# A change to a kernel

A Trainium2 kernel in raw Bass. Each change is traced through the code before it is run; then its result is given, and at the end why.

## The inputs

From the reference program:

~~~python
kernel_name = 'mk_xattn_ffn_d2_seqx_r8_2e4a65'
~~~

The reference program's inputs, by name, type and shape:

~~~text
x: float32 [16, 128, 128]
ctx_768: float32 [16, 128, 96]
L0_xattn_wq: float32 [128, 128]
L0_xattn_bq: float32 [128]
L0_xattn_wk: float32 [96, 128]
L0_xattn_bk: float32 [128]
L0_xattn_wv: float32 [96, 128]
L0_xattn_bv: float32 [128]
L0_xattn_wo: float32 [128, 128]
L0_xattn_bo: float32 [128]
L0_ffn_gate_w: float32 [8, 128]
L0_ffn_We: float32 [8, 128, 128]
L1_xattn_Wq: float32 [128, 1024]
L1_xattn_Wk: float32 [96, 1024]
L1_xattn_Wv: float32 [96, 1024]
L1_xattn_Wo: float32 [1024, 128]
L1_xattn_bo: float32 [128]
L1_xattn_q_down: float32 [128, 32]
L1_xattn_q_up: float32 [32, 1024]
L1_xattn_q_alpha: float32 [1]
L1_xattn_k_down: float32 [96, 32]
L1_xattn_k_up: float32 [32, 1024]
L1_xattn_k_alpha: float32 [1]
L1_xattn_v_down: float32 [96, 32]
L1_xattn_v_up: float32 [32, 1024]
L1_xattn_v_alpha: float32 [1]
L1_xattn_o_down: float32 [1024, 32]
L1_xattn_o_up: float32 [32, 128]
L1_xattn_o_alpha: float32 [1]
L1_xattn_Wk_ipa: float32 [96, 1024]
L1_xattn_Wv_ipa: float32 [96, 1024]
L1_ffn_router_w1: float32 [128, 128]
L1_ffn_router_w2: float32 [128, 16]
L1_ffn_w1: float32 [16, 128, 256]
L1_ffn_w2: float32 [16, 128, 256]
L1_ffn_w3: float32 [16, 256, 128]
~~~

## The kernel

This version passes the check below. Parts that the changes do not touch are left out, as marked.

~~~python
from contextlib import ExitStack
import concourse.bass as bass
from concourse import mybir
F32 = mybir.dt.float32
BF16 = mybir.dt.bfloat16
I32 = mybir.dt.int32
ALU = mybir.AluOpType
ACT = mybir.ActivationFunctionType
X = mybir.AxisListType.X
B, S, D = 16, 128, 128
C = 96
H = 16
D0 = D // H
D1 = 64
ID = H * D1
RANK = 32
IPA = 4
# ... lines 18 to 23 left out
CH = 4
NCH = H // CH
BANK = 512
def named(make, prefix, names):
    return type(prefix, (), {name: make(f"{prefix}_{name}") for name in names.split()})
def after(eng, sem, value):
    if not isinstance(value, int) or value >= 1:
        eng.wait_ge(sem, value)
def there(b):
    return not isinstance(b, int) or 0 <= b < B
def there_expert(e):
    return not isinstance(e, int) or e < E1
def pipelined(eng, body, before_last=None):
    for b in (-1, 0, 1):
        body(b, b % 2)
    with eng.Fori(0, (B - 4) // 4) as i:
        for k in range(4):
            body(i * 4 + (k + 2), k % 2)
    for b in (B - 2, B - 1, B):
        if b == B - 1 and before_last:
            before_last()
        body(b, b % 2)
def build_program(nc, T, out):
    with ExitStack() as ctx:
        def sb(name, shape, dt=F32):
# ... lines 49 to 60 stand in the diff
        ident_bf = sb("ident_bf", [128, 128], BF16)
        pick = sb("pick", [H, H, 128], BF16)
        minus_half = sb("minus_half", [128, B])
        x_all = sb("x_all", [128, B, D])
        ctx_all = sb("ctx_all", [128, B, C])
        stats = sb("stats", [128, B, 6])
        mv = sb("mv", [128, B, 2])
        veps = sb("veps", [128, B])
        rstd = sb("rstd", [128, B, 1])
# ... lines 70 to 89 left out
        early = Arena("early", 15872)
        late = Arena("late", 11776)
        wide = Arena("wide", 8192)
        ctx_in = sb("ctx_in", [128, 2, 128])
        xn = sb("xn", [128, 2, D])
        xT = sb("xT", [128, 2, 128])
        cT = sb("cT", [128, 2, 128])
        qT = sb("qT", [128, 2, 128])
        q_bf = sb("q_bf", [128, 2, 128], BF16)
# ... lines 99 to 111 stand in the diff
        pT = sb("pT", [128, 2, CH, 128])
        rsum = sb("rsum", [128, 2, H])
        o = wide.take([128, 2, ID])
        oT = wide.take([128, 2, 8, 128])
        attn1_slots = late.at
        wq0 = early.take([D, D])
        wk0 = early.take([C, D])
# ... lines 119 to 126 stand in the diff
        lower = sb("lower", [128, E0, E0])
        ys = early.take([128, 2, E0, D])
        ysum = sb("ysum", [128, 2, D])
        attn0_end, early.at = early.at, 0
        xn0 = early.take([128, B, D])
        xT0 = early.take([128, B, 128])
        lg = early.take([128, B, E0])
        beat = early.take([128, B, E0, E0])
        tie = early.take([128, B, E0, E0])
        nbeat = early.take([128, B, E0])
        top0 = early.take([128, B])
        ew = early.take([128, B, E0])
# ... lines 139 to 143 left out
        early.at = attn0_end
# ... lines 145 to 155 left out
        ipa_pT = sb("ipa_pT", [H * IPA + 1, 2, 128])
# ... lines 157 to 160 left out
        ext = late.take([C + RANK, 2, C])
# ... lines 162 to 187 left out
        xT4, hT4 = (kT[:, n, :, :].rearrange("p (n k) t -> p n k t", n=4) for n in range(2))
        oh = kT
# ... lines 190 to 193 left out
        ex_sum = sb("ex_sum", [128, 2, 1])
        top = sb("top", [128, 2, CAP])
        top_at = sb("top_at", [128, 2, CAP], mybir.dt.uint32)
        top_at_f = sb("top_at_f", [128, 2, CAP])
        slot_at = sb("slot_at", [128, B, EG])
# ... lines 199 to 210 stand in the diff
                            "smax maxed negT negT_sb score exp pv rsum o oTr0 oTr1 oT_sb proj x_new stats "
                            "ipa_score ipa_step ipa_sub ipa_exp ipa_p ipa_turn ipa_pT")
        R = named(sem, "r", "wide count xn tr xT hid h logit step ex turned slot")
        G = named(sem, "g", "xn row turned oh got xg")
        X1 = named(sem, "x", "w0 w1 w2 w3 gv silu h eo eo_act eo_dve")
        w_in = (X1.w0, X1.w1, X1.w2, X1.w3)
        Y = named(sem, "y", "sum x_new stored")
        turn_bank = [bank[n] for n in (0, 3, 4, 7)]
        def down_rows(n):
            return slice(0, RANK) if n == 0 else slice(C, C + RANK)
# ... lines 221 to 223 left out
        def engines_meet(eng, n):
            eng.drain().then_inc(phase_end, 1)
            eng.wait_ge(phase_end, 5 * n)
        def act_exp(act, Z, keys, width, b, j):
            act.wait_ge(Z.score, b * NCH + j + 1)
            after(act, Z.pv, b * NCH + j - 1)
            act.activation(pT[0:keys, j % 2, :, :], blocks(SCB[j % 2], keys), ACT.Exp,
                           scale=float(width) ** -0.5).then_inc(Z.exp, 1)
        def dve_max(dve, Z, f, j, column, keys):
            dve.wait_ge(Z.smax, f * NCH + j + 1)
            after(dve, Z.negT, f)
            dve.tensor_reduce(negmax[:, column:column + CH], blocks(MAXB)[:, :, 0:keys], X, ALU.max,
                              negate=True).then_inc(Z.maxed, 1)
        def dve_negmaxT(dve, Z, f, uf, to):
            dve.wait_ge(Z.negT, f + 1)
            dve.tensor_copy(negmaxT[0:H, uf, :], to[0:H, 0:128]).then_inc(Z.negT_sb, 1)
        def dve_xn(dve, Z, b, u):
            dve.tensor_scalar(xn[:, u, :], x_all[:, b, :], mv[:, b, 0:1], rstd[:, b, :],
                              ALU.subtract, ALU.mult).then_inc(Z.xn, 1)
        def dve_residual(dve, Z, t, add):
            dve.tensor_tensor(x_all[:, t, :], add, x_all[:, t, :], ALU.add).then_inc(Z.x_new, 1)
# ... lines 245 to 264 stand in the diff
        def experts(eng, first, body):
            first(0, 0, 0)
            with eng.Fori(0, EG - 1) as i:
                for q in range(4):
# ... lines 269 to 273 left out
        def eo_got(q, half, n):
            return bank[4 + 2 * (q % 2) + half][32 * n:32 * n + 32, 0:2 * D].rearrange("p (k d) -> p k d", k=2)
        def eo_rows(g, q, half, n):
            return eo_all[32 * q:32 * q + 32, :, :, :].rearrange("p (h k n) g d -> p h n g k d", h=2, k=2)[:, half, n, g, :, :]
        @block.sync
        def _(sp):
            def load(first, end, x_done, ctx_done):
# ... lines 281 to 296 stand in the diff
                sp.dma_start(w[0:rows, :], T["L1_xattn_" + name]).then_inc(got.attn1, 16)
            sp.dma_start(wo1[:, :, :], T["L1_xattn_Wo"].rearrange("(c p) n -> p c n", p=128)).then_inc(got.attn1, 16)
            sp.dma_start(ipa_v[H * IPA:H * IPA + 1, :, :], T["L1_xattn_bo"].rearrange("(a b n) -> a b n", a=1, b=1)
                         .broadcast_to((1, B, D))).then_inc(got.attn1, 16)
            for n, name in enumerate("qkvo"):
                sp.dma_start(alpha[:, n:n + 1], T[f"L1_xattn_{name}_alpha"].rearrange("(a n) -> a n", a=1)
                             .broadcast_to((128, 1))).then_inc(got.attn1, 16)
            for n, (name, rows) in enumerate((("q", D), ("k", C), ("v", C))):
                sp.dma_start(down[0:rows, n, :], T[f"L1_xattn_{name}_down"]).then_inc(got.attn1, 16)
                sp.dma_start((up_q[:, :], wk1[C:C + RANK, :], wv1[C:C + RANK, :])[n], T[f"L1_xattn_{name}_up"])\
                    .then_inc(got.attn1, 16)
            sp.dma_start(down_o[:, :, :], T["L1_xattn_o_down"].rearrange("(c p) r -> p c r", p=128)).then_inc(got.attn1, 16)
            sp.dma_start(up_o[:, :], T["L1_xattn_o_up"]).then_inc(got.attn1, 16)
            sp.dma_start(ctx_ipa[:, :], T["ctx_768"][:, ORG:S, :].rearrange("b j c -> b j c")).then_inc(got.attn1, 16)
            sp.dma_start(wki[:, :], T["L1_xattn_Wk_ipa"]).then_inc(got.attn1, 16)
            sp.dma_start(wvi[:, :], T["L1_xattn_Wv_ipa"]).then_inc(got.attn1, 16)
# ... lines 313 to 341 left out
        def _(pool):
            pool.memset(minus_half[:, :], -0.5).then_inc(made.consts, 1)
            pool.memset(ident[:, :], 0.0).then_inc(made.ident, 1)
            pool.memset(ident_bf[:, :], 0.0).then_inc(made.ident, 1)
            pool.wait_ge(made.ident, 2)
            for m in (ident, ident_bf):
                pool.affine_select(out=m[:, :], in_=m[:, :], compare_op=ALU.not_equal, fill=1.0, base=0,
                                   pattern=[[-1, 128]], channel_multiplier=1).then_inc(made.ident, 1)
            pool.memset(hmask[:, :], 1.0).then_inc(made.hmask, 1)
            for base, way in ((0, 1), (D0 - 1, -1)):
                pool.wait_ge(made.hmask, 1 if way == 1 else 2)
                pool.affine_select(out=hmask[:, :], in_=hmask[:, :], compare_op=ALU.is_ge, fill=0.0, base=base,
                                   pattern=[[-D0 * way, H]], channel_multiplier=way).then_inc(made.hmask, 1)
            pool.memset(negmax[:, :], 0.0).then_inc(made.consts, 1)
            pool.tensor_copy(ext[:, :, :], ident[:, 0:C].unsqueeze(1).broadcast_to((128, 2, C))).then_inc(made.ext, 1)
            def rstds(n, first, end):
                pool.wait_ge(ln.veps, 2 * n - 1 if first == 0 else 2 * n)
# ... lines 359 to 388 stand in the diff
            pool.memset(ipa_kT, 0.0).then_inc(W.zeros, 1)
            pool.memset(ipa_vT, 0.0).then_inc(W.zeros, 1)
            pool.memset(lower[:, :, :], 1.0).then_inc(F.lower, 1)
            pool.wait_ge(F.lower, 1)
# ... lines 393 to 395 left out
            pool.memset(mT[C:128, :, :], 0.0).then_inc(made.pad, 1)
            pool.wait_ge(made.pad, 2)
            pool.wait_ge(W.made, 19)
            pool.memset(v1[:, :, :, D1:D1 + 1], 1.0)
            rstds(3, 0, B - 2)
            rstds(3, B - 2, B)
            engines_meet(pool, 2)
            def body(b, u):
                f, uf = b + 1, 1 - u
                if isinstance(b, int) and b == -1:
                    pool_ctx(pool, Z, 0, 0)
                    pool_ctx(pool, Z, 1, 1)
                if there(b + 2) and not (isinstance(b, int) and b == -1):
                    pool_ctx(pool, Z, b + 2, u)
# ... lines 410 to 416 left out
            pool.tensor_copy(rw2_wide[:, :].rearrange("p (b n) -> p b n", b=8)[:, :, 0:E1],
                             rw2[:, :].unsqueeze(1).broadcast_to((D, 8, E1))).then_inc(R.wide, 1)
            rstds(4, 0, B - 2)
            rstds(4, B - 2, B)
            engines_meet(pool, 3)
            def body(b, u):
                pool.wait_ge(R.tr, 4)
                after(pool, G.got, b - 1)
                pool.tensor_copy(xn[:, u, :], xn_all[:, b, :]).then_inc(G.xn, 1)
            body(0, 0)
            body(1, 1)
            with pool.Fori(0, B // 2 - 1) as i:
                body(i * 2 + 2, 0)
                body(i * 2 + 3, 1)
            engines_meet(pool, 4)
# ... lines 432 to 439 stand in the diff
                    dve.bn_aggr(mv[:, b, :], stats[:, b, :]).then_inc(ln.mv, 1)
                dve.wait_ge(ln.mv, (n - 1) * B + end)
                dve.tensor_scalar(veps[:, first:end], mv[:, first:end, 1], EPS, None, ALU.add).then_inc(ln.veps, 1)
            def first_statistics(first, end, loaded):
                dve.wait_ge(loaded, 16)
# ... lines 445 to 505 stand in the diff
            dve.tensor_copy(gateT[:, :], TB[:, 0:E0]).then_inc(F.gateT, 1)
            dve.wait_ge(F.lower, 2)
            normalize(xn0, B - 2, B, 4, F.xn)
            steps = 0
            def step(ins):
                nonlocal steps
                steps += 1
                ins.then_inc(F.step, 1)
# ... lines 514 to 516 left out
            step(dve.tensor_copy(lg[:, :, :], PB[0][:, 0:B * E0].rearrange("p (b e) -> p b e", b=B)))
# ... lines 518 to 532 left out
            def body(b, u):
                t, half = b - 1, E0 // 2
# ... lines 535 to 562 left out
            def norm(b, u, j):
                dve.wait_ge(Z.pv, b * NCH + j + 1)
                got_o = OB[j % 2][:, 0:CH * (D1 + 1)].rearrange("p (h d) -> p h d", h=CH)
                sums = rsum[:, u, CH * j:CH * j + CH]
                dve.reciprocal(sums, got_o[:, :, D1]).then_inc(Z.rsum, 1)
                dve.wait_ge(Z.rsum, b * NCH + j + 1)
                dve.tensor_tensor(o[:, u, CH * D1 * j:CH * D1 * (j + 1)].rearrange("p (h d) -> p h d", h=CH),
                                  got_o[:, :, 0:D1], sums.unsqueeze(2).broadcast_to((128, CH, D1)), ALU.mult)\
                    .then_inc(Z.o, 1)
# ... lines 572 to 687 left out
            def body(b, u):
                after(dve, G.turned, b - 1)
                for g in range(EG):
                    ins = dve.tensor_scalar(oh_bf[:, u, g, :], count[:, :], slot_at[:, b, g:g + 1], None, ALU.is_equal)
                ins.then_inc(G.row, 1)
# ... lines 693 to 703 left out
            def body(e, g, q):
                if there_expert(e + 1):
                    gated(e + 1, g, q + 1)
                for k in range(EG):
                    dve.tensor_scalar(ohw[:, e, k, :], count[:, :], slot_at[:, e, k:k + 1],
                                      slot_w[:, e, k:k + 1], ALU.is_equal, ALU.mult)
                dve.wait_ge(X1.eo, e + 1)
                for n in range(4):
                    ins = dve.tensor_copy(eo_rows(g, q, 1, n), eo_got(q, 1, n))
                ins.then_inc(X1.eo_dve, 1)
# ... lines 714 to 716 left out
            with dve.Fori(0, B // 2) as i:
                for u in range(2):
                    b = i * 2 + u
                    dve.wait_ge(Y.sum, b + 1)
                    dve.tensor_tensor(x_all[:, b, :], bank[u][:, 0:D], x_all[:, b, :], ALU.add).then_inc(Y.x_new, 1)
        @block.scalar
# ... lines 723 to 756 stand in the diff
                act.activation(xT0[:, 4 * n:4 * n + 4, :], blocks(turn_bank[n]), ACT.Copy).then_inc(F.xT, 1)
            act.wait_ge(F.step, 3)
            act.activation(ew[:, :, :], ew[:, :, :], ACT.Exp).then_inc(F.ex, 1)
            act.wait_ge(got.attn1, 16 * 20)
            act.activation(alpha[:, :], alpha[:, :], ACT.Copy, scale=1.0 / RANK).then_inc(W.alpha, 1)
            act.wait_ge(W.alpha, 1)
            act.wait_ge(W.turned, 3)
            act.wait_ge(made.ext, 1)
            for n, to in enumerate((downT[:, 0, :], ext[C:C + RANK, 0, :], ext[C:C + RANK, 1, :])):
                rows = down_rows(n)
                act.activation(to, blocks(PB[1])[rows, n, 0:(D, C, C)[n]], ACT.Copy, scale=alpha[rows, n:n + 1])\
                    .then_inc(W.downT, 1)
            for n in range(2):
                act.activation(downT[:, 1 + 4 * n:5 + 4 * n, :], blocks(SCB[n], RANK), ACT.Copy,
                               scale=alpha[0:RANK, 3:4]).then_inc(W.downT, 1)
# ... lines 772 to 808 left out
            for b in range(B):
                act.wait_ge(F.y, b + 1)
                after(act, F.ysum, b - 1)
                for e in range(E0 // 2):
                    act.activation(ys[:, b % 2, e, :], blocks((SCB, OB)[b % 2][0])[:, e, :], ACT.Copy,
                                   scale=ffn_w[:, b, e:e + 1]).then_inc(F.ys0, 1)
# ... lines 815 to 866 left out
            def body(b, u):
                t = b - 1
                if there(b):
                    act.wait_ge(G.turned, b + 1)
                    after(act, G.got, b - 1)
                    act.activation(oh[:, u, 0:4, 0:128], blocks(bank[u]), ACT.Copy).then_inc(G.oh, 1)
                if there(t):
                    act.wait_ge(G.got, t + 1)
                    act.activation(xgT[:, t, :, :], bank[2 + (1 - u)][:, :].rearrange("p (e s) -> p e s", e=E1), ACT.Copy)\
                        .then_inc(G.xg, 1)
# ... lines 877 to 884 left out
            def silus(e, g, q):
                for c in range(2):
                    act.wait_ge(X1.gv, 2 * e + c + 1)
                    after(act, X1.h, 2 * e + c - 1)
                    act.activation(sg[:, c, :], bank[2 * c][:, :], ACT.Silu).then_inc(X1.silu, 1)
            def body(e, g, q):
                if there_expert(e + 1):
                    silus(e + 1, g, q + 1)
                act.wait_ge(X1.eo, e + 1)
                for n in range(4):
                    ins = act.activation(eo_rows(g, q, 0, n), eo_got(q, 0, n), ACT.Copy)
                ins.then_inc(X1.eo_act, 1)
            act.drain().then_inc(X1.eo_act, 2)
            experts(act, silus, body)
            engines_meet(act, 5)
        @block.tensor
# ... lines 901 to 990 stand in the diff
            def logits(n):
                pe.wait_ge(F.xT, n + 1)
                for b in range(4 * n, 4 * n + 4):
                    mm = pe.matmul(PB[0][:, E0 * b:E0 * b + E0], xT0[:, b, :], gateT[:, :], start=True, stop=True)
                mm.then_inc(F.logit, 1)
            for n in range(4):
                pe.wait_ge(F.xn, 4 * n + 4)
# ... lines 998 to 1000 left out
                for k in range(4):
                    mm = pe.transpose(blocks(turn_bank[n])[:, k, :], xn0[:, 4 * n + k, :], ident[:, :])
                mm.then_inc(F.tr, 1)
# ... lines 1004 to 1014 left out
            def fold(s):
# ... lines 1016 to 1018 left out
                if s < 2:
                    for c in range(4):
                        part = slice(128 * (4 * s + c), 128 * (4 * s + c) + 128)
                        pe.matmul(blocks(to)[:, c, :], wq1[:, part], ident[:, :], start=True, stop=False)
                        mm = pe.matmul(blocks(to)[:, c, :], up_q[:, part], downT[:, 0, :], start=False, stop=True)
                elif s < 4:
                    for c in range(4):
                        part = slice(128 * (4 * (s - 2) + c), 128 * (4 * (s - 2) + c) + 128)
# ... lines 1027 to 1078 left out
            def maxima(f, uf, j):
                if j == 0:
                    pe.wait_ge(Z.x_bf, f + 1)
                pe.wait_ge(Z.k_bf, 2 * f + 1 + j // 2)
                after(pe, Z.maxed, f * NCH + j)
                pe.matmul(blocks(MAXB)[:, :, 0:ORG], x_bf[:, uf, :], k_bf[:, uf, CH * j:CH * j + CH, 0:ORG],
                          start=True, stop=True).then_inc(Z.smax, 1)
            def scores(b, u, j):
                if j == 0:
                    for s in (Z.negT_sb, Z.k0_sb, Z.k1_sb, Z.k2_sb, Z.k3_sb):
                        pe.wait_ge(s, b + 1)
                after(pe, Z.exp, b * NCH + j - 1)
                for g in range(CH):
                    h = CH * j + g
                    to = blocks(SCB[j % 2], ORG)[:, g, :]
                    pe.matmul(to, pick[0:H, h, 0:ORG], negmaxT[0:H, u, :], start=True, stop=False)
                    mm = pe.matmul(to, kT[:, u, h, 0:ORG], xT[:, u, :], start=False, stop=True)
                mm.then_inc(Z.score, 1)
            def values(b, u, j):
                pe.wait_ge(Z.exp, b * NCH + j + 1)
                if j == 0:
                    pe.wait_ge(Z.v0_sb, b + 1)
                    pe.wait_ge(Z.v1_sb, b + 1)
                after(pe, Z.o, b * NCH + j - 1)
                for g in range(CH):
                    mm = pe.matmul(OB[j % 2][:, (D1 + 1) * g:(D1 + 1) * (g + 1)], pT[0:ORG, j % 2, g, :],
                                   v1[0:ORG, u, CH * j + g, :], start=True, stop=True)
                mm.then_inc(Z.pv, 1)
# ... lines 1107 to 1273 left out
~~~

## The check

Each version is built for the chip and then run in the instruction-level simulator with its race detector on. The run must end, and the outputs must be finite and agree with the reference within bounds. A version can fail by a data race, a semaphore race, a deadlock, NaN or inf, wrong values, a read of memory that it has not written, or a refusal by the build. The simulator fills memory that was never written with NaN and refuses most reads of bytes that still belong to an earlier tile. The race detector takes semaphore waits and drains, with what follows from them, as order. Queue order serves between TensorE's matmuls and transposes, except in the row-tile case below; on another engine it does not order a compute instruction's write after an earlier compute instruction's read, whatever the distance. It also counts as data races, when nothing orders them, two engines on one PSUM bank and 32-partition quadrant, reads included; two matmuls from different row tiles of one tiling mode into one bank and quadrant; and two Pool instructions in which different Q7 cores both read or both write the same 16 partitions, the cores being counted from each operand's start partition. A wait on an engine's compute instruction covers its earlier compute instructions. Most reads of SBUF or PSUM bytes last written under another tensor's name are refused, padding included.

## Change 1, to the kernel above

~~~diff
--- before.py
+++ after.py
@@ -49,12 +49,17 @@
             return ctx.enter_context(nc.sbuf_tensor(name, shape, dt))
         def sem(name):
             return ctx.enter_context(nc.semaphore(name))
-        bank = [ctx.enter_context(nc.psum_tensor(f"bank{n}", [128, BANK], F32)) for n in range(8)]
+        banks = ctx.enter_context(nc.psum_tensor("bank", [128, 8, BANK], F32))
+        bank = [banks[:, n, :] for n in range(8)]
+        TURN0, OUT0 = bank[0], bank[1]
+        MAX0, SC0 = banks[:, 2:4, :], banks[:, 4:8, :]
         MAXB = bank[0]
         SCB = bank[1:3]
         OB = bank[3:5]
         PB = bank[5:7]
         TB = bank[7]
+        def tile_rows(i):
+            return slice(32 * i, 32 * i + 32)
         def blocks(b_, rows=128):
             return b_[0:rows, :].rearrange("p (g n) -> p g n", g=CH)
         ident = sb("ident", [128, 128])
@@ -99,13 +104,26 @@
         kT = wide.take([128, 2, H, S])
         x_bf = sb("x_bf", [128, 2, 128], BF16)
         k_bf = late.take([128, 2, H, 128], BF16)
-        qm = early.take([128, 2, H, 128])
-        km_bf = early.take([128, 2, H, 128], BF16)
-        vm = early.take([128, 2, 2, 8, 136])
+        qm0 = early.take([128, 4, CH, 128])
+        p0T = early.take([128, 2, CH, CH, 128])
+        vm0 = early.take([128, 5, CH, 128])
+        km0 = early.take([128, 3, CH, 128], BF16)
+        early.take([128, 1024])
         attn0_slots = early.at
-        o0T = sb("o0T", [64 + 1, 2, 2, 128])
-        rsum0 = sb("rsum0", [64, 2, 2, 128])
+        cT0 = kT[0:C, 0, :, :]
+        k0T = sb("k0T", [128, 4, 128])
+        q0T = sb("q0T", [128, 2, 128])
+        q0_bf = sb("q0_bf", [128, 3, 128], BF16)
+        xn_in = sb("xn_in", [128, 3, D])
+        negmax0 = sb("negmax0", [128, 2, 128], BF16)
+        negmax0T = sb("negmax0T", [128, 2, 128], BF16)
+        rsum0 = sb("rsum0", [128, 2, 128])
+        o0T = sb("o0T", [128, 2, 128])
         hmask = sb("hmask", [128, H])
+        own_row = sb("own_row", [128, CH])
+        first_row = sb("first_row", [128, CH])
+        own_col = sb("own_col", [128, CH, 128])
+        pick0 = sb("pick0", [128, CH, 128], BF16)
         v1 = late.take([128, 2, H, D1 + 1])
         negmax = sb("negmax", [128, 128], BF16)
         negmaxT = sb("negmaxT", [128, 2, 128], BF16)
@@ -119,8 +137,10 @@
         bq0 = sb("bq0", [128, 1])
         bk0 = sb("bk0", [128, 1])
         wv0 = early.take([C, D])
-        bv0 = early.take([128, D])
-        wo0 = early.take([64 + 1, 2, D])
+        bv0 = sb("bv0", [128, 1])
+        bv0_wide = early.take([128, 128])
+        bias0 = early.take([128, D])
+        wo0 = early.take([128, D])
         gate_in = sb("gate_in", [E0, D])
         gateT = early.take([D, E0])
         we = early.take([D, E0, D])
@@ -199,12 +219,12 @@
         slot_w = sb("slot_w", [128, B, EG])
         ipa_v_dram = nc.dram_tensor("ipa_v_scratch", (B, 2 * IPA, 8, D), F32, kind="Internal").ap()
         block = ctx.enter_context(nc.Block())
-        made = named(sem, "made", "ext consts ident pick hmask vm0 vm1 ones pad")
+        made = named(sem, "made", "ext consts ident pick hmask masks cols bias_w bias_p bias ones pad")
         got = named(sem, "got", "x0 x ctx0 ctx attn0 ffn0 attn1 ipa route stored")
         ln = named(sem, "ln", "stats mv veps rstd")
         phase_end = sem("phase_end")
-        A = named(sem, "a", "ctx_in xn tr xc_T qk qm km km_pool v q_sb k_sb v_sb q_bf k_bf smax maxed negT negT_sb "
-                            "score exp pv rsum o oTr oT_sb proj x_new stats")
+        A = named(sem, "a", "ctx_tr cT xn xb tr xT qkv q_sb q_bf k_sb vm km qm smax maxed negT negT_sb "
+                            "score exp pv rsum o proj x_new stats")
         F = named(sem, "f", "gate_tr gateT lower xn tr xT logit step ex slot y ys0 ys1 ysum x_new stats")
         W = named(sem, "w", "turned downT alpha zeros made taken out back")
         Z = named(sem, "z", "ctx_in xn tr xc_T x_bf k0 k1 k2 k3 v0 v1 k0_sb k1_sb k2_sb k3_sb v0_sb v1_sb k_bf "
@@ -245,20 +265,10 @@
             dve.wait_ge(Z.x_new, t + 1)
         def dve_stats(dve, Z, t):
             dve.bn_stats(stats[:, t, :], x_all[:, t, :]).then_inc(Z.stats, 1)
-        def pe_transpose_in(pe, Z, to, f, uf, freed):
-            pe.wait_ge(Z.xn, f + 1)
-            pe.wait_ge(Z.ctx_in, f + 1)
-            after(pe, Z.v_sb, freed)
-            pe.transpose(to[:, 0:128], xn[:, uf, :], ident[:, :])
-            pe.transpose(to[:, 128:256], ctx_in[:, uf, :], ident[:, :]).then_inc(Z.tr, 1)
         def act_transposed_in(act, Z, of, f, uf):
             act.wait_ge(Z.tr, f + 1)
             act.activation(xT[:, uf, :], of[:, 0:128], ACT.Copy).then_inc(Z.xc_T, 1)
             act.activation(cT[:, uf, :], of[:, 128:256], ACT.Copy).then_inc(Z.xc_T, 1)
-        def empty_values(eng, u, made_vm):
-            eng.memset(vm[:, u, :, :, :], 0.0).then_inc(made_vm, 1)
-            eng.wait_ge(made_vm, 1)
-            eng.memset(vm[:, u, :, :, 64:64 + D0], 1.0).then_inc(made_vm, 1)
         def pool_ctx(pool, Z, b, u):
             after(pool, Z.tr, b - 1)
             pool.tensor_copy(ctx_in[:, u, 0:C], ctx_all[:, b, :]).then_inc(Z.ctx_in, 1)
@@ -281,16 +291,15 @@
                 sp.dma_start(x_all[:, first:end, :], T["x"][first:end, :, :].rearrange("b s d -> s b d")).then_inc(x_done, 16)
                 sp.dma_start(ctx_all[:, first:end, :], T["ctx_768"][first:end, :, :].rearrange("b s c -> s b c"))\
                     .then_inc(ctx_done, 16)
-            load(0, 2, got.x0, got.ctx0)
+            load(0, 4, got.x0, got.ctx0)
             sp.dma_start(wq0[:, :], T["L0_xattn_wq"]).then_inc(got.attn0, 16)
             sp.dma_start(wk0[:, :], T["L0_xattn_wk"]).then_inc(got.attn0, 16)
-            for bias, name in ((bq0, "L0_xattn_bq"), (bk0, "L0_xattn_bk")):
+            for bias, name in ((bq0, "L0_xattn_bq"), (bk0, "L0_xattn_bk"), (bv0, "L0_xattn_bv")):
                 sp.dma_start(bias[:, :], T[name].rearrange("(p a) -> p a", a=1)).then_inc(got.attn0, 16)
             sp.dma_start(wv0[:, :], T["L0_xattn_wv"]).then_inc(got.attn0, 16)
-            sp.dma_start(bv0[:, :], T["L0_xattn_bv"].rearrange("(a n) -> a n", a=1).broadcast_to((128, D))).then_inc(got.attn0, 16)
-            sp.dma_start(wo0[0:64, :, :], T["L0_xattn_wo"].rearrange("(a p) n -> p a n", a=2)).then_inc(got.attn0, 16)
-            sp.dma_start(wo0[64:65, 1, :], T["L0_xattn_bo"].rearrange("(a n) -> a n", a=1)).then_inc(got.attn0, 16)
-            load(2, B, got.x, got.ctx)
+            sp.dma_start(wo0[:, :], T["L0_xattn_wo"]).then_inc(got.attn0, 16)
+            sp.dma_start(bias0[:, :], T["L0_xattn_bo"].rearrange("(a n) -> a n", a=1).broadcast_to((128, D))).then_inc(got.attn0, 16)
+            load(4, B, got.x, got.ctx)
             sp.dma_start(gate_in[:, :], T["L0_ffn_gate_w"]).then_inc(got.ffn0, 16)
             sp.dma_start(we[:, :, :], T["L0_ffn_We"].rearrange("e d m -> d e m")).then_inc(got.ffn0, 16)
             for w, rows, name in ((wq1, D, "Wq"), (wk1, C, "Wk"), (wv1, C, "Wv")):
@@ -359,30 +368,39 @@
                 pool.tensor_tensor(rstd[:, first:end, 0], veps[:, first:end], minus_half[:, first:end], ALU.pow)\
                     .then_inc(ln.rstd, 1)
             pool.memset(ctx_in[:, :, C:128], 0.0).then_inc(made.pad, 1)
-            pool.wait_ge(got.ctx0, 16)
-            pool_ctx(pool, A, 0, 0)
-            pool_ctx(pool, A, 1, 1)
-            rstds(1, 0, 2)
+            for g in range(CH):
+                cols = own_col[:, g, :].rearrange("p (i c) -> p i c", i=4)
+                pool.memset(cols, 0.0).then_inc(made.cols, 1)
+                pool.wait_ge(made.cols, 2 * g + 1)
+                pool.memset(cols[:, :, D0 * g:D0 * g + D0], 1.0).then_inc(made.cols, 1)
+            rstds(1, 0, 4)
+            pool.memset(negmax0[:, :, :], 0.0).then_inc(made.consts, 1)
             pool.memset(pick[:, :, :], 0.0).then_inc(made.pick, 1)
             pool.wait_ge(made.pick, 1)
             pool.affine_select(out=pick[:, :, :], in_=pick[:, :, :], compare_op=ALU.not_equal, fill=1.0,
                                base=0, pattern=[[-1, H], [0, 128]], channel_multiplier=1).then_inc(made.pick, 1)
-            def body(b, u):
-                f, uf = b + 1, 1 - u
-                if isinstance(b, int) and b == 0:
-                    empty_values(pool, 1, made.vm1)
-                    rstds(1, 2, B)
-                    pool.wait_ge(got.ctx, 16)
-                if there(f):
-                    pool.wait_ge(A.k_sb, f + 1)
-                    after(pool, A.smax, (f - 1) * NCH)
-                    half = (128, H // 2, 128)
-                    pool.tensor_tensor(km_bf[:, uf, H // 2:H, :], kT[:, uf, 0, :].unsqueeze(1).broadcast_to(half),
-                                       hmask[:, H // 2:H].unsqueeze(2).broadcast_to(half), ALU.mult)\
-                        .then_inc(A.km_pool, 1)
-                if there(b + 2) and not (isinstance(b, int) and b == -1):
-                    pool_ctx(pool, A, b + 2, u)
-            pipelined(pool, body)
+            wide0 = (128, CH, 128)
+            own_rows = own_row[:, :].unsqueeze(2).broadcast_to(wide0)
+            pool.wait_ge(made.masks, 1)
+            pool.wait_ge(made.bias, 1)
+            def body(b):
+                a, c = b + 4, b + 3
+                if b == -3:
+                    rstds(1, 4, B)
+                if there(a):
+                    pool.wait_ge(A.xn, a + 1)
+                    pool.tensor_tensor(x_all[:, a, :], x_all[:, a, :], bias0[:, :], ALU.add).then_inc(A.xb, 1)
+                if there(c):
+                    pool.wait_ge(A.k_sb, c + 1)
+                    after(pool, A.smax, 2 * (c - 2))
+                    pool.tensor_tensor(km0[:, c % 3, :, :], k0T[:, c % 4, :].unsqueeze(1).broadcast_to(wide0), own_rows,
+                                       ALU.mult).then_inc(A.km, 1)
+                    pool.wait_ge(A.q_sb, c + 1)
+                    after(pool, A.score, 2 * (c - 3))
+                    pool.tensor_tensor(qm0[:, c % 4, :, :], q0T[:, c % 2, :].unsqueeze(1).broadcast_to(wide0), own_rows,
+                                       ALU.mult).then_inc(A.qm, 1)
+            for b in range(-4, B):
+                body(b)
             rstds(2, 0, B - 2)
             rstds(2, B - 2, B)
             engines_meet(pool, 1)
@@ -432,8 +450,7 @@
             engines_meet(pool, 5)
         @block.vector
         def _(dve):
-            for ones in (o0T[64:65, :, :, :], ipa_pT[H * IPA:H * IPA + 1, :, :]):
-                dve.memset(ones, 1.0).then_inc(made.ones, 1)
+            dve.memset(ipa_pT[H * IPA:H * IPA + 1, :, :], 1.0).then_inc(made.ones, 1)
             def variances(stats_done, n, first, end):
                 dve.wait_ge(stats_done, end)
                 for b in range(first, end):
@@ -445,61 +462,75 @@
                 for b in range(first, end):
                     dve_stats(dve, ln, b)
                 variances(ln.stats, 1, first, end)
-            first_statistics(0, 2, got.x0)
+            first_statistics(0, 4, got.x0)
+            dve.wait_ge(made.hmask, 3)
+            dve.tensor_reduce(own_row[:, :], hmask[:, :].rearrange("p (i g) -> p g i", g=CH), X, ALU.add)\
+                .then_inc(made.masks, 1)
+            dve.wait_ge(made.ident, 4)
+            dve.tensor_reduce(first_row[:, :], ident[:, :].rearrange("p (i r) -> p r i", i=4)[:, 0:CH, :], X, ALU.add)\
+                .then_inc(made.masks, 1)
+            dve.wait_ge(made.masks, 2)
+            dve.tensor_copy(pick0[:, :, :], first_row[:, :].unsqueeze(2).broadcast_to((128, CH, 128))).then_inc(made.masks, 1)
+            def xn0_of(b):
+                dve.tensor_scalar(xn_in[:, b % 3, :], x_all[:, b, :], mv[:, b, 0:1], rstd[:, b, :],
+                                  ALU.subtract, ALU.mult).then_inc(A.xn, 1)
             dve.wait_ge(ln.rstd, 1)
-            dve_xn(dve, A, 0, 0)
-            empty_values(dve, 0, made.vm0)
+            xn0_of(0)
             dve.wait_ge(got.attn0, 16 * 8)
-            dve.wait_ge(made.consts, 2)
-            dve.wait_ge(made.hmask, 3)
+            dve.tensor_copy(bv0_wide[:, :], bv0[:, :].broadcast_to((128, 128))).then_inc(made.bias_w, 1)
+            dve.wait_ge(made.bias_p, 1)
+            dve.tensor_tensor(bias0[:, :], OUT0[:, 0:D], bias0[:, :], ALU.add).then_inc(made.bias, 1)
+            dve.wait_ge(made.consts, 3)
+            dve.wait_ge(made.cols, 2 * CH)
             def normalize(to, first, end, rstds_done, done):
                 dve.wait_ge(ln.rstd, rstds_done)
                 for b in range(first, end):
                     dve.tensor_scalar(to[:, b, :], x_all[:, b, :], mv[:, b, 0:1], rstd[:, b, :],
                                       ALU.subtract, ALU.mult).then_inc(done, 1)
-            def norm(t, ut):
-                dve.wait_ge(A.pv, t * NCH + NCH)
-                dve.reciprocal(rsum0[:, ut, :, :], OB[ut][64:128, 0:256].rearrange("p (a n) -> p a n", a=2))\
-                    .then_inc(A.rsum, 1)
-                dve.wait_ge(A.rsum, t + 1)
-                dve.tensor_tensor(o0T[0:64, ut, :, :], OB[ut][0:64, 0:256].rearrange("p (a n) -> p a n", a=2),
-                                  rsum0[:, ut, :, :], ALU.mult).then_inc(A.o, 1)
-            def body(b, u):
-                f, t, uo = b + 1, b - 1, 1 - u
-                if isinstance(b, int) and b == 0:
-                    first_statistics(2, B, got.x)
+            def maxima(m, pair):
+                dve.wait_ge(A.smax, 2 * m + pair + 1)
+                after(dve, A.negT, m - 1)
+                to = negmax0[:, m % 2, :].rearrange("p (i r) -> p i r", i=4)[:, 2 * pair:2 * pair + 2, 0:CH]
+                dve.tensor_reduce(to, MAX0.rearrange("p i (g n) -> p i g n", g=CH), X, ALU.max, negate=True)\
+                    .then_inc(A.maxed, 1)
+            def body(b):
+                c, n, m, t, y = b + 3, b + 1, b + 2, b - 1, b - 2
+                if b == -3:
+                    first_statistics(4, B, got.x)
+                if there(n):
+                    dve.wait_ge(A.negT, n + 1)
+                    dve.tensor_copy(negmax0T[:, n % 2, :], OUT0[:, 256:384]).then_inc(A.negT_sb, 1)
+                if there(y):
+                    dve.wait_ge(A.proj, y + 1)
+                    dve.wait_ge(A.xb, y + 1)
+                    dve_residual(dve, A, y, OUT0[:, 384:512])
+                if there(m):
+                    maxima(m, 0)
+                if there(y):
+                    dve_stats(dve, A, y)
+                if there(c):
+                    dve.wait_ge(A.qkv, c + 1)
+                    dve.wait_ge(A.q_bf, c + 1)
+                    if there(b + 4):
+                        dve.wait_ge(A.xT, b + 5)
+                    dve.tensor_tensor(vm0[:, c % 5, :, :], TURN0[:, 384:512].unsqueeze(1).broadcast_to((128, CH, 128)),
+                                      own_col[:, :, :], ALU.mult).then_inc(A.vm, 1)
+                if b == -3:
+                    dve.wait_ge(ln.rstd, 2)
+                if there(b + 5):
+                    xn0_of(b + 5)
+                if there(m):
+                    maxima(m, 1)
                 if there(t):
-                    norm(t, uo)
-                if isinstance(b, int) and b == B:
-                    normalize(xn0, 0, B - 2, 3, F.xn)
-                if there(f):
-                    dve.wait_ge(A.q_sb, f + 1)
-                    dve.tensor_tensor(qm[:, uo, :, :], qT[:, uo, :].unsqueeze(1).broadcast_to((128, H, 128)),
-                                      hmask[:, :].unsqueeze(2).broadcast_to((128, H, 128)), ALU.mult)\
-                        .then_inc(A.qm, 1)
-                    if isinstance(f, int) and f < 2:
-                        dve.wait_ge((made.vm0, made.vm1)[f], 2)
-                    dve.wait_ge(A.v, f + 1)
-                    dve.tensor_tensor(vm[:, uo, :, :, 0:D0],
-                                      PB[1][:, 0:D].rearrange("p (a h d) -> p a h d", a=2, h=8),
-                                      bv0[:, :].rearrange("p (a h d) -> p a h d", a=2, h=8), ALU.add)\
-                        .then_inc(A.v_sb, 1)
-                if isinstance(b, int) and b == 0:
-                    dve.wait_ge(ln.rstd, 2)
-                if there(b + 2):
-                    dve_xn(dve, A, b + 2, u)
-                if there(t):
-                    dve.wait_ge(A.proj, t + 1)
-                    dve_residual(dve, A, t, TB[:, 0:D])
-                if there(f):
-                    dve_max(dve, A, f, 0, 0, S)
-                if there(t):
-                    dve_stats(dve, A, t)
-                if there(f):
-                    for j in range(1, NCH):
-                        dve_max(dve, A, f, j, CH * j, S)
-                    dve_negmaxT(dve, A, f, uo, TB)
-            pipelined(dve, body, lambda: variances(A.stats, 2, 0, B - 2))
+                    dve.wait_ge(A.pv, t + 1)
+                    dve.reciprocal(rsum0[:, t % 2, :], OUT0[:, 128:256]).then_inc(A.rsum, 1)
+                    dve.wait_ge(A.rsum, t + 1)
+                    dve.tensor_tensor(o0T[:, t % 2, :], OUT0[:, 0:128], rsum0[:, t % 2, :], ALU.mult).then_inc(A.o, 1)
+            for b in range(-4, B + 2):
+                if b == B:
+                    variances(A.stats, 2, 0, B - 2)
+                body(b)
+            normalize(xn0, 0, B - 2, 3, F.xn)
             variances(A.stats, 2, B - 2, B)
             engines_meet(dve, 1)
             dve.wait_ge(F.gate_tr, 1)
@@ -723,34 +754,30 @@
         def _(act):
             act.preload_act_table(ACT.Exp)
             act.wait_ge(got.attn0, 16 * 8)
-            act.wait_ge(made.hmask, 3)
-            def body(b, u):
-                f, uf = b + 1, 1 - u
-                if there(f):
-                    act_transposed_in(act, A, PB[1], f, uf)
-                if there(b):
-                    act_exp(act, A, S, D0, b, 0)
-                if there(f):
-                    act.wait_ge(A.qk, f + 1)
-                    act.activation(qT[:, uf, :], PB[0][:, 0:128], ACT.Identity, bias=bq0[:, :])\
-                        .then_inc(A.q_sb, 1)
-                    act.activation(q_bf[:, uf, :], PB[0][:, 0:128], ACT.Identity, bias=bq0[:, :])\
-                        .then_inc(A.q_bf, 1)
-                    act.activation(kT[:, uf, 0, :], PB[0][:, 128:256], ACT.Identity, bias=bk0[:, :])\
-                        .then_inc(A.k_sb, 1)
-                    act.wait_ge(A.k_sb, f + 1)
-                    for h in range(H // 2):
-                        if h == 4 and there(b):
-                            act_exp(act, A, S, D0, b, 1)
-                        ins = act.activation(km_bf[:, uf, h, :], kT[:, uf, 0, :], ACT.Copy, scale=hmask[:, h:h + 1])
-                        if h % CH == CH - 1:
-                            ins.then_inc(A.km, 1)
-                elif there(b):
-                    act_exp(act, A, S, D0, b, 1)
-                if there(b):
-                    act_exp(act, A, S, D0, b, 2)
-                    act_exp(act, A, S, D0, b, 3)
-            pipelined(act, body)
+            def body(b):
+                a, c, n = b + 4, b + 3, b + 4
+                if n < 4:
+                    act.wait_ge(A.ctx_tr, n + 1)
+                    act.activation(cT0[:, 4 * n:4 * n + 4, :], blocks(SC0[:, n, :], C), ACT.Copy).then_inc(A.cT, 1)
+                if there(c):
+                    act.wait_ge(A.qkv, c + 1)
+                if there(a):
+                    act.wait_ge(A.tr, a + 1)
+                    act.activation(xT[:, a % 2, :], TURN0[:, 0:128], ACT.Copy).then_inc(A.xT, 1)
+                if there(c):
+                    act.activation(k0T[:, c % 4, :], TURN0[:, 256:384], ACT.Identity, bias=bk0[:, :]).then_inc(A.k_sb, 1)
+                    after(act, A.qm, c - 1)
+                    act.activation(q0T[:, c % 2, :], TURN0[:, 128:256], ACT.Identity, bias=bq0[:, :]).then_inc(A.q_sb, 1)
+                    act.activation(q0_bf[:, c % 3, :], TURN0[:, 128:256], ACT.Identity, bias=bq0[:, :]).then_inc(A.q_bf, 1)
+                if there(b):
+                    after(act, A.pv, b - 1)
+                    for pair in range(2):
+                        act.wait_ge(A.score, 2 * b + pair + 1)
+                        act.activation(p0T[:, b % 2, 2 * pair:2 * pair + 2, :, :],
+                                       SC0[:, 2 * pair:2 * pair + 2, :].rearrange("p i (g n) -> p i g n", g=CH), ACT.Exp,
+                                       scale=float(D0) ** -0.5).then_inc(A.exp, 1)
+            for b in range(-4, B):
+                body(b)
             engines_meet(act, 1)
             for n in range(4):
                 act.wait_ge(F.tr, n + 1)
@@ -901,90 +928,82 @@
         def _(pe):
             pe.wait_ge(made.ident, 4)
             pe.wait_ge(made.pad, 1)
-            pe.wait_ge(made.ones, 2)
+            pe.wait_ge(made.ones, 1)
+            def turn_ctx(n):
+                pe.wait_ge(got.ctx0 if n == 0 else got.ctx, 16)
+                for k in range(4):
+                    mm = pe.transpose(blocks(SC0[:, n, :], C)[:, k, :], ctx_all[:, 4 * n + k, :], ident[:, :])
+                mm.then_inc(A.ctx_tr, 1)
+            def maxima(m, pair):
+                pe.wait_ge(A.km, m + 1)
+                pe.wait_ge(A.q_bf, m + 1)
+                after(pe, A.maxed, 2 * m + pair - (1 - pair))
+                for i in (2 * pair, 2 * pair + 1):
+                    mm = pe.matmul(MAX0[:, i % 2, :], q0_bf[tile_rows(i), m % 3, :], km0[tile_rows(i), m % 3, :, :],
+                                   start=True, stop=True)
+                mm.then_inc(A.smax, 1)
+            def scores(b):
+                pe.wait_ge(A.negT_sb, b + 1)
+                pe.wait_ge(A.qm, b + 1)
+                pe.wait_ge(A.cT, 4)
+                after(pe, A.exp, 2 * b)
+                for g in range(CH):
+                    for i in range(4):
+                        pe.matmul(SC0[:, i, 128 * g:128 * g + 128], pick0[tile_rows(i), g, :], negmax0T[tile_rows(i), b % 2, :],
+                                  start=(g == 0), stop=False)
+                for i in range(4):
+                    mm = pe.matmul(SC0[:, i, :], k0T[tile_rows(i), b % 4, :], qm0[tile_rows(i), b % 4, :, :],
+                                   start=False, stop=True)
+                    if i % 2 == 1:
+                        mm.then_inc(A.score, 1)
+            def values(t):
+                pe.wait_ge(A.exp, 2 * t + 2)
+                pe.wait_ge(A.vm, t + 1)
+                after(pe, A.negT_sb, min(t + 3, B))
+                after(pe, A.x_new, t)
+                for part, of in ((0, vm0[:, t % 5, :, :]), (128, own_col)):
+                    for g in range(CH):
+                        for i in range(4):
+                            mm = pe.matmul(OUT0[tile_rows(i), part:part + 128], of[:, g, tile_rows(i)],
+                                           p0T[:, t % 2, i, g, :], start=(g == 0), stop=(g == CH - 1))
+                mm.then_inc(A.pv, 1)
+            def body(b):
+                a, c, n, m, t, y = b + 4, b + 3, b + 1, b + 2, b - 1, b - 2
+                if b + 4 < 4:
+                    turn_ctx(b + 4)
+                after(pe, A.xT, min(a, B))
+                after(pe, A.vm, min(c, B))
+                if there(a):
+                    pe.wait_ge(A.xn, a + 1)
+                    pe.transpose(TURN0[:, 0:128], xn_in[:, a % 3, :], ident[:, :]).then_inc(A.tr, 1)
+                if there(c):
+                    pe.wait_ge(A.xT, c + 1)
+                    pe.wait_ge(A.cT, c // 4 + 1)
+                    pe.matmul(TURN0[:, 256:384], wk0[:, :], cT0[:, c, :], start=True, stop=True)
+                    pe.matmul(TURN0[:, 128:256], wq0[:, :], xT[:, c % 2, :], start=True, stop=True)
+                    pe.matmul(TURN0[:, 384:512], cT0[:, c, :], wv0[:, :], start=True, stop=True).then_inc(A.qkv, 1)
+                after(pe, A.o, min(y + 1, B))
+                if there(n):
+                    pe.wait_ge(A.maxed, 2 * n + 2)
+                    pe.matmul(OUT0[:, 256:384], negmax0[:, n % 2, :], ident_bf[:, :], start=True, stop=True)\
+                        .then_inc(A.negT, 1)
+                if there(y):
+                    pe.matmul(OUT0[:, 384:512], o0T[:, y % 2, :], wo0[:, :], start=True, stop=True).then_inc(A.proj, 1)
+                if there(m):
+                    maxima(m, 0)
+                if there(b):
+                    scores(b)
+                if there(m):
+                    maxima(m, 1)
+                if there(t):
+                    values(t)
             pe.wait_ge(got.attn0, 16 * 8)
-            def maxima(f, uf, j):
-                if j < 2:
-                    pe.wait_ge(A.km, 2 * f + j + 1)
-                else:
-                    pe.wait_ge(A.km_pool, f + 1)
-                after(pe, A.maxed, f * NCH + j)
-                pe.matmul(blocks(MAXB), q_bf[:, uf, :], km_bf[:, uf, CH * j:CH * j + CH, :],
-                          start=True, stop=True).then_inc(A.smax, 1)
-            def scores(b, u, j):
-                if isinstance(b, int) and b == 0:
-                    pe.wait_ge(made.pick, 2)
-                if j == 0:
-                    pe.wait_ge(A.negT_sb, b + 1)
-                    pe.wait_ge(A.qm, b + 1)
-                    pe.wait_ge(A.k_sb, b + 1)
-                after(pe, A.exp, b * NCH + j - 1)
-                for g in range(CH):
-                    h = CH * j + g
-                    to = blocks(SCB[j % 2])[:, g, :]
-                    pe.matmul(to, pick[0:H, h, :], negmaxT[0:H, u, :], start=True, stop=False)
-                    mm = pe.matmul(to, kT[:, u, 0, :], qm[:, u, h, :], start=False, stop=True)
-                mm.then_inc(A.score, 1)
-            def values(b, u, j):
-                pe.wait_ge(A.exp, b * NCH + j + 1)
-                if isinstance(b, int) and b == 0:
-                    pe.wait_ge(made.vm0, 2)
-                if j == 0:
-                    pe.wait_ge(A.v_sb, b + 1)
-                    after(pe, A.o, b - 1)
-                half = j // 2
-                for g in range(CH):
-                    h = CH * (j % 2) + g
-                    own = vm[:, u, half, :, :].rearrange("p h c -> p (h c)")[:, 128 * h:128 * h + 128]
-                    mm = pe.matmul(OB[u][:, half * 128:half * 128 + 128], own, pT[:, j % 2, g, :],
-                                   start=(h == 0), stop=(h == 7))
-                mm.then_inc(A.pv, 1)
-            def body(b, u):
-                f, t, uo = b + 1, b - 1, 1 - u
-                if there(f):
-                    pe_transpose_in(pe, A, PB[1], f, uo, f)
-                if there(b):
-                    scores(b, u, 0)
-                if there(f):
-                    pe.wait_ge(A.xc_T, 2 * f + 2)
-                    after(pe, A.km, 2 * f)
-                    pe.matmul(PB[0][:, 0:128], wq0[:, :], xT[:, uo, :], start=True, stop=True)
-                    pe.matmul(PB[0][:, 128:256], wk0[:, :], cT[0:C, uo, :], start=True, stop=True).then_inc(A.qk, 1)
-                    pe.matmul(PB[1][:, 0:D], cT[0:C, uo, :], wv0[:, :], start=True, stop=True).then_inc(A.v, 1)
-                if there(b):
-                    scores(b, u, 1)
-                if there(t):
-                    pe.wait_ge(A.o, t + 1)
-                    if there(f):
-                        after(pe, A.negT_sb, f)
-                    pe.matmul(TB[:, 0:D], o0T[0:64, uo, 0, :], wo0[0:64, 0, :], start=True, stop=False)
-                    pe.matmul(TB[:, 0:D], o0T[:, uo, 1, :], wo0[:, 1, :], start=False, stop=True).then_inc(A.proj, 1)
-                if there(b):
-                    values(b, u, 0)
-                if there(f):
-                    maxima(f, uo, 0)
-                if there(b):
-                    scores(b, u, 2)
-                if there(f):
-                    maxima(f, uo, 1)
-                if there(b):
-                    values(b, u, 1)
-                if there(f):
-                    maxima(f, uo, 2)
-                if there(b):
-                    scores(b, u, 3)
-                if there(f):
-                    maxima(f, uo, 3)
-                if there(b):
-                    values(b, u, 2)
-                if there(f):
-                    after(pe, A.x_new, f - 1)
-                    pe.wait_ge(A.maxed, f * NCH + NCH)
-                    pe.matmul(TB[0:H, 0:128], negmax[:, 0:H], ident_bf[:, :], start=True, stop=True)\
-                        .then_inc(A.negT, 1)
-                if there(b):
-                    values(b, u, 3)
-            pipelined(pe, body)
+            pe.wait_ge(made.bias_w, 1)
+            pe.matmul(OUT0[:, 0:D], bv0_wide[:, :], wo0[:, :], start=True, stop=True).then_inc(made.bias_p, 1)
+            pe.wait_ge(made.masks, 3)
+            pe.wait_ge(made.bias, 1)
+            for b in range(-4, B + 2):
+                body(b)
             engines_meet(pe, 1)
             pe.wait_ge(got.ffn0, 32)
             pe.transpose(TB[:, 0:E0], gate_in[:, :], ident[0:E0, 0:E0]).then_inc(F.gate_tr, 1)
~~~

### Trace

1. Hunks in order.
 - Banks: one PSUM tensor `bank` [128, 8, 512]; TURN0 is bank 0, OUT0 bank 1, MAX0 banks 2-3, SC0 banks 4-7; `tile_rows` is added.
 - Buffers: qm0, p0T, vm0, km0 and a filler in `early`; cT0 aliases kT; new rings k0T, q0T, q0_bf, xn_in, negmax0, negmax0T, o0T; masks own_row, first_row, own_col, pick0.
 - Weights: bv0 becomes a column; bv0_wide, bias0, wo0 are reshaped.
 - Semaphores: new `made` and `A` names.
 - Helpers pe_transpose_in and empty_values are removed.
 - DMA: the first load is 4 batches; attn0 is reordered.
 - Pool, DVE, ACT and PE: the layer-0 loop is rewritten as unrolled `range(-4, ...)`.

2. Space. The old slots in `early` take qm 4096 + km 2048 + vm 4352 = 10496 words. The new ones take 2048 + 4096 + 2560 + 768 + 1024 = 10496. The weights take 128 + 256 before and 128 + 128 + 128 after. The arena is unchanged. The separate `sb` tensors grow by roughly 7 KiB; the whole total cannot be formed because allocations are left out.

3. Do the setup counts agree? attn0 gets wq, wk, three biases, wv, wo, bo: eight DMAs, matching `16 * 8`. `made.consts` gets minus_half, negmax, negmax0, matching the wait for 3. `made.cols` gets two per g, matching `2 * CH`. `made.masks` reaches 3 from the vector queue alone. The bias handshake runs bias_w, PE matmul into OUT0, bias_p, DVE add, then `made.bias`; PE and Pool both wait on it. No count is missing.

4. Values. Rows 32i + 8g hold head 4i + g. `own_row[p, g]` sums hmask over i, so one head per 32-row tile is kept. `negmax0` columns 32i + g become rows 32i + g after the transpose, and pick0 selects row g in each tile. Since softmax weights sum to one, adding bv·wo + bo to x_all is the same as biasing v. The algebra holds.

5. Do row tiles clash in PSUM? In `scores`, tile i writes bank 4+i only. The g == 0 matmul starts the bank, the other g find cleared bits and overwrite, and k0T accumulates on all 512 columns. In `maxima`, tiles 0 and 2 share bank 2. Pair 1 waits maxed >= 2m+1, which is the read of pair 0. Pair 0 waits only 2m-1, but `pe.wait_ge(A.maxed, 2 * n + 2)` with n = m-1 gives 2m earlier in the same body. That ordering is supplied by the wait on n.

6. TURN0. At b = -4 the transpose of x 0 lands and ACT copies xT. At b = -3 PE waits xT >= 1, transposes x 1, then issues k, q, v. ACT waits `A.qkv` before its reads, and DVE waits q_bf >= c+1, which covers ACT's earlier reads, before its vm read. At the next trip PE waits `after(pe, A.vm, min(c, B))`. In a middle trip b = 4: a = 8, c = 7, vm >= 7 means batch 6 has been read. At b = 12, c = 15 and no transpose remains. PE, ACT and DVE are therefore in turn on bank 0.

7. Startup progress. DVE body -4 produces xn 1; body -3 runs the later statistics, Pool answers with rstd 2, PE needs only xn 2 for qkv 1 and tr 2, and ACT supplies q_bf. Turn_ctx n writes banks 4 to 7 before `scores` waits cT >= 4. xn_in slot b+5 is reused after `A.xT >= b+5`, so batch b+2 was transposed. No cycle appears in these trips.

8. OUT0 is one bank with four column ranges: values at 0:256, negT at 256:384, proj at 384:512. PE body order is: `after(pe, A.o, min(y + 1, B))`, the negT matmul with `.then_inc(A.negT, 1)`, the proj matmul with `.then_inc(A.proj, 1)`, then maxima, scores, values. The question is whether every DVE read of bank 1 lies between ordered PE writes.

9. Is the start of each trip ordered? At b = 2, o >= 1 is the last bank-1 read of DVE body 1. At b = 0 there is no o yet, but maxed >= 4 follows negT_sb 0 on the vector queue, so that write is covered. `values(t)` waits negT_sb min(t+3, B) and x_new t; at b = 2, t = 1, this is 4 and 1, covering the negT copy and the residual read. Those ends are closed.

10. Between negT and proj, at b = 2 (n = 3, y = 0), PE issues negT and increments A.negT to 4, then issues `pe.matmul(OUT0[:, 384:512], o0T[:, y % 2, :], wo0[:, :], ...)`. No wait stands between them. DVE body 2 runs `dve.wait_ge(A.negT, n + 1)`, satisfied by the negT matmul alone, and then `dve.tensor_copy(negmax0T[:, n % 2, :], OUT0[:, 256:384])`. Its wait on A.proj comes only after that copy.

11. Could some other wait order the pair? The proj matmul follows negT on TensorE, but a wait on negT covers earlier PE instructions, not later ones. PE next waits negT_sb only inside `values`, and inside `scores` with b+1 = 3, which belongs to the previous copy; both come after proj. PE's earlier waits (o >= 1, maxed >= 8) name DVE work before this copy. So DVE may read bank 1, all four quadrants, while TensorE writes bank 1, all four quadrants. The columns differ, but the Trainium skill's PSUM page states that a collision goes by bank and quadrant, not address, disjoint columns included. The removed loop put `after(pe, A.negT_sb, f)` before its proj matmul into TB; the new loop has no such wait there.

12. Extent. It needs n there and y there, so b = 2 to 14, thirteen trips. At b = 0 and 1 there is no proj, and at b = 15 there is no negT. After the copy, DVE waits A.proj and reads the residual, and `values` waits x_new, so the rest of the bank's traffic stays ordered.

13. Remaining places, briefly. Pool's add to x_all waits xn, after the statistics and normalization reads; the residual waits xb. km0 reuse waits smax, qm0 reuse waits score, p0T reuse waits pv. o0T slot t%2 is rewritten after a later pv; PE issued proj t-2 before that values group. Column tiles in `values` start at 0, 32, 64, 96 with K = 128, which is legal.

14. Weighing. Nothing printed shows a build refusal, a hang or wrong arithmetic ahead of trip b = 2. The unguarded pair, DVE's negT copy against PE's proj write on bank 1, exists on every schedule, and is expected to be reported as a PSUM bank conflict, a data race.

Verdict before the run: it fails with a data race (chance of passing: 6 in 100).

### Result

The version failed with a data race.

~~~text
PsumBankConflict: PSUM bank conflict (core 0): DVE READ(bank) and the earlier PE WRITE(bank) both use PSUM bank 1, partitions 0-31, and nothing orders them: the earlier instruction is PE instruction #135 and engine DVE is only synchronized with PE instructions through #134.
Prior Instruction I-3722 :  PE Matmult out=[dt.float32@bank_set+896:[[4096, 128], [1, 128]]] in=[dt.float32@early_set+11136:[[15872, 128], [1, 128]], dt.float32@o0T_set:[[256, 128], [1, 128]]] start_tensor_calc=True stop_tensor_calc=True tile_size=(128, 128) tile_position=(0, 0)  update:S[a_proj]++1
Current Instruction I-615 : DVE TensorCopy wait:S[a_negT]>=4 out=[dt.bfloat16@negmax0T_set+128:[[256, 128], [1, 128]]] in=[dt.float32@bank_set+768:[[4096, 128], [1, 128]]]  update:S[a_negT_sb]++1
~~~

## Trying a fix

Steps 10 and 11 found this: PE #135 (I-3722, `a_proj`) follows the negT matmul that I-615's `a_negT` >= 4 covers, on bank 1. The copy's wait must cover both writes, so the repair issues proj first; no further wait is needed and no similar printed place was found.

~~~diff
--- before.py
+++ after.py
@@ -984,10 +984,10 @@
                     pe.matmul(TURN0[:, 384:512], cT0[:, c, :], wv0[:, :], start=True, stop=True).then_inc(A.qkv, 1)
                 after(pe, A.o, min(y + 1, B))
+                if there(y):
+                    pe.matmul(OUT0[:, 384:512], o0T[:, y % 2, :], wo0[:, :], start=True, stop=True).then_inc(A.proj, 1)
                 if there(n):
                     pe.wait_ge(A.maxed, 2 * n + 2)
                     pe.matmul(OUT0[:, 256:384], negmax0[:, n % 2, :], ident_bf[:, :], start=True, stop=True)\
                         .then_inc(A.negT, 1)
-                if there(y):
-                    pe.matmul(OUT0[:, 384:512], o0T[:, y % 2, :], wo0[:, :], start=True, stop=True).then_inc(A.proj, 1)
                 if there(m):
                     maxima(m, 0)
~~~

The wait on `A.negT` now covers proj as well, and the next write to bank 1, in `values`, waits for the copy and the residual. Proj needs only `A.o`, which is waited for just before it, so no cycle arises. No count or space changes. The rings and the other banks recount cleanly; the risk left is a hidden fault in later trips or in layer 1, whose lines are partly left out. Chance of passing: 85 in 100.

The patched version passed the check.

The run confirms that proj ahead of negT cures the fault in the simulator; the patched version was not run on a chip. The cause's "The copy's wait must cover both writes" is too strong: a wait by PE on `A.negT_sb` before the old proj matmul would also order the pair. Since this is the one hunk patched, the pass rests on it alone.

## Why change 1 failed

The deciding rule comes from the check and the PSUM page: a conflict goes by bank and 32-partition quadrant, so disjoint columns do not help. On a chip the page measures a TensorE write against a VectorE read as `PSUM_COLLISION`, with mostly wrong data read; a chip run of this kernel: not run. Before the change, `after(pe, A.negT_sb, f)` protected the proj matmul into `TB`.

The trace in hindsight. Steps 10 and 11 decided it, and step 12's thirteen trips, b = 2 to 14, recount correctly. Step 1 is loose on names: `bv0_wide` and `bias0` are new, not reshaped, and `o0T` is an old tensor with a new shape. Step 7's `xn 1` has to be read as batch 1: the count 1 comes from `xn0_of(0)` ahead of the loop, and body -4 brings the count to 2.

Step 2 left the total space open on paper; the failing version was built and ran up to this conflict, which settles it. That run does not settle steps 4 and 13 beyond the conflict. The patched version, which differs only in the order of two matmuls, clears them in the simulator.

To carry over. When a change packs several matmul results into one PSUM bank by columns, check that each reader's wait covers every matmul already free to issue into that bank and quadrant, not just the one that made its columns.
